# A change to a kernel

A Trainium2 kernel in raw Bass. Each change is traced through the code before it is run; then its result is given, and at the end why.

## The inputs

From the reference program:

~~~python
kernel_name = 'mk_flamingo_gated_d2_seqx_r8_6b66bd'
~~~

The reference program's inputs, by name, type and shape:

~~~text
x: float32 [8, 56, 128]
ctx_1024: float32 [8, 1500, 128]
g_xattn: float32 [2]
g_ffn: float32 [2]
L0_xattn_Wq: float32 [128, 128]
L0_xattn_bq: float32 [128]
L0_xattn_Wk: float32 [128, 128]
L0_xattn_bk: float32 [128]
L0_xattn_Wv: float32 [128, 128]
L0_xattn_bv: float32 [128]
L0_xattn_Wo: float32 [128, 128]
L0_xattn_bo: float32 [128]
L0_ffn_gate_w: float32 [128, 8]
L0_ffn_gate_b: float32 [8]
L0_ffn_w1: float32 [8, 128, 512]
L0_ffn_b1: float32 [8, 512]
L0_ffn_w2: float32 [8, 512, 128]
L0_ffn_b2: float32 [8, 128]
L1_xattn_ln_g: float32 [128]
L1_xattn_ln_b: float32 [128]
L1_xattn_cln_g: float32 [128]
L1_xattn_cln_b: float32 [128]
L1_xattn_Wq: float32 [128, 1024]
L1_xattn_Wkv: float32 [128, 128]
L1_xattn_Wo: float32 [1024, 128]
L1_xattn_Wff1: float32 [128, 1024]
L1_xattn_Wff2: float32 [512, 128]
L1_ffn_w1: float32 [512, 128]
L1_ffn_conv_w: float32 [512, 1, 3]
L1_ffn_conv_b: float32 [512]
L1_ffn_w2: float32 [128, 512]
~~~

## The kernel

This version passes the check below. Parts that the changes do not touch are left out, as marked.

~~~python
import concourse.bass as bass
from concourse import mybir
from contextlib import ExitStack
import struct
B, S, D = 8, 56, 128
NK = 1500
H = 16
KT, NT = 125, 12
NK_PAD = NK + 4
HS = H * S
HALF = HS // 2
RT = 2 * S
TOK = B * S
NTT = TOK // RT
CH, NCH = 500, 3
TPC = CH // KT
NH2 = 2 * NT
DK0, DK1 = 8, 64
NE, FF = 8, 512
FC = FF // 128
EPS = 1e-5
# ... lines 22 to 26 left out
SHUFFLED_AT, INVERTED_AT, SCALED_AT = 1, ((2, 3), (3, 4, 5, 6)), (4, 6)
# ... lines 28 to 36 stand in the diff
KV_WEIGHTS_AT = (8, 12, 17)
# ... lines 38 to 40 left out
ROUND = 12582912.0
# ... lines 42 to 44 left out
        self.rows, self.tiles = 128, HS // 128
        self.nmax = self.tiles * NCH
# ... lines 47 to 49 left out
        self.before = self.scheduled(before, banks, 2)
# ... lines 51 to 54 left out
        schedule, held, last, turn = [[] for _ in range(NH2)], {}, None, 0
# ... lines 56 to 84 left out
L1 = Layer(1, 64, 64, (7, 1),
           spread("C", 0, (0, 0, 1)) + spread("T", 0, (2, 2, 2)),
           BESIDE1 + spread("M", 1, AHEAD1, 8), BESIDE1 + spread("M", 1, placed(2, 2, 1, 1, 1, 1, 2, 1, 2, 1, 2, 1, 2, 2)),
           BESIDE1 + spread("M", 1, AHEAD1, 8))
# ... lines 89 to 92 left out
AX = mybir.AxisListType
def need(eng, sem, value):
    if isinstance(value, int) and value <= 0:
        return
    eng.wait_ge(sem, value)
# ... lines 98 to 119 left out
def build(nc, t, out):
    ctx = ExitStack()
    with ctx:
# ... lines 123 to 125 left out
        def sem(name):
            return ctx.enter_context(nc.semaphore(name))
        bank = [ctx.enter_context(nc.psum_tensor(f"bank{i}", [128, 512], fp32)) for i in range(8)]
# ... lines 129 to 131 left out
        ident = sb("ident", [128, 128])
        identb = sb("identb", [128, 128], bf16)
        ones = sb("ones", [128, 128])
# ... lines 135 to 139 left out
        tgates = sb("tgates", [128, 4])
# ... lines 141 to 151 left out
        w1 = sb("w1", [128, NE, FF])
        b1 = sb("b1", [128, NE, FC])
        w2 = sb("w2", [128, NE, FC, 128])
# ... lines 155 to 160 left out
        wff1 = sb("wff1", [128, 2 * FC, 128])
        wff2 = sb("wff2", [128, FC, 128])
        lng = sb("lng", [128, 4])
        bw1 = sb("bw1", [128, FF])
        bw2 = sb("bw2", [128, FC, 128])
        bw2t = sb("bw2t", [128, FC, 128], bf16)
        convw = sb("convw", [128, FC, 3])
        convb = sb("convb", [128, FC])
        ctxN = sb("ctxN", [KT, 2, NT, 128])
        xT = sb("xT", [128, 2, NK])
# ... lines 171 to 182 left out
        QB = sb("QB", [128, B, HS], bf16)
        QM = QB
        P = sb("P", [KT, RING_OWN, HALF])
        O2 = sb("O2", [128, H // 2, TOK])
# ... lines 187 to 196 left out
        zT = sb("zT", [128, TOK])
        hT = O2[:].rearrange("p (a c) n -> p a c n", a=2)
        bvb = rsum[:, 224:224 + RT]
# ... lines 200 to 206 stand in the diff
            return QS[:].rearrange("p b (g j q) -> p b g j q", g=4, j=4)[:, :, g, j, :]
        gates_in = halves[:, 0:2 * TOK].rearrange("p (a n) -> p a n", a=2)
        nident = P[0:64, RING_OWN - 1, 0:32].bitcast(bf16)
        def sT(c):
            return w1[:].rearrange("p e f -> p (e f)")[:, c * TOK:c * TOK + TOK]
# ... lines 212 to 237 left out
        sm1 = sb("sm1", [128, 24, NTT])
        dispT = rsum[0:NE, :]
# ... lines 240 to 254 stand in the diff
        def attention_sems(n):
# ... lines 256 to 260 left out
            return {k: sem(f"{k}_{n}") for k in names} \
                | {f"ctx_in{par}": sem(f"ctx_in{par}_{n}") for par in range(2)} \
                | ({f"{k}{par}": sem(f"{k}{par}") for k in ("khi_stacked", "klo_stacked") for par in range(2)} if n == 0 else {})
        A0, A1 = attention_sems(0), attention_sems(1)
# ... lines 265 to 268 left out
        def add_tile(unit, eng, A, b, half, t_):
# ... lines 270 to 272 left out
            else:
                need(eng, A[f"sum{half}"], (NT - 1) * b + t_ - 1)
# ... lines 275 to 286 stand in the diff
                sp.dma_start(dst, src).then_inc(s, 16)
# ... lines 288 to 321 left out
            def weights_of(step):
# ... lines 323 to 330 left out
                elif step == 1:
                    for g in range(4):
                        for lo, n, head in ((0, 24, g // 2 * 8 + g % 2 * 3), (24, 8, g // 2 * 8 + 6 + g % 2)):
                            rows, dims = slice(32 * g + lo, 32 * g + lo + n), slice(head * DK0, head * DK0 + n)
# ... lines 335 to 345 left out
                elif step == 6:
                    for j in range(2):
                        sp.dma_start(wq1[:, :, j, :], t["L1_xattn_Wq"].rearrange("d (h e) -> d h e", h=H)).then_inc(bc_in, 16)
                    for j, k in enumerate(("ln_g", "ln_b", "cln_g", "cln_b")):
                        sp.dma_start(lng[:, j:j + 1], t["L1_xattn_" + k].rearrange("(p o) -> p o", o=1)).then_inc(bc_in, 16)
                    sp.dma_start(wkv1[:], t["L1_xattn_Wkv"]).then_inc(bc_in, 16)
            def late_weights():
                for a in range(2):
                    sp.dma_start(wo1[64 * a:64 * a + 64], t["L1_xattn_Wo"].rearrange("(a k p) d -> a p k d", a=2, k=8)[a])\
# ... lines 355 to 361 stand in the diff
            def fetch_raw(b):
# ... lines 363 to 366 left out
                sp.dma_start(xT[:, b % 2], t["ctxT"][b]).then_inc(A1[f"raw_in{b % 2}"], 16)
# ... lines 368 to 376 left out
            def fetch_stats(b):
                need(sp, A1["stats_v"], STATS * (b - 2) + 1 if b >= 6 else 0)
                sp.dma_start(stats_context(b), ctx_h[b]).then_inc(A1[f"stats_in{b % 2}"], 16)
            def copy_khi(b):
                sp.wait_ge(A1["tr_evac"], NCH * (b + 1))
                sp.dma_start(low_keys(b)[0:64, 0:NK], main_keys(b)[0:64, 0:NK]).then_inc(A1[f"khi_copied{b % 3}"], 16)
# ... lines 383 to 385 left out
            fetch1(3)
# ... lines 387 to 392 stand in the diff
            fetch_stats(7)
# ... lines 394 to 396 left out
            for b in range(2, B):
# ... lines 398 to 407 stand in the diff
            def put(name, dst, value):
                nc.gpsimd.memset(dst, value).then_inc(fill, 1)
# ... lines 410 to 415 left out
            def estimate_rstd(var, r, tmp, n, width, done):
                p = slice(0, n)
                def step(ins):
                    ins.then_inc(done[0], 1)
                    done[1] += 1
                    need(pool, done[0], done[1])
                step(nc.gpsimd.tensor_tensor(r, var, powers[p, 0, 0:width], ALU.pow))
                step(nc.gpsimd.tensor_tensor(tmp, var, r, ALU.mult))
                step(nc.gpsimd.tensor_tensor(tmp, tmp, r, ALU.mult))
                step(nc.gpsimd.tensor_tensor(tmp, tmp, powers[p, 0, 0:width], ALU.mult))
# ... lines 426 to 435 stand in the diff
                estimate_rstd(st_work[0:KT, par, 2, :], stb[0:KT, b, :], st_work[0:KT, par, 3, :], KT, NT, [A1["rstd"], 6 * b])\
                    .then_inc(A1["rstd"], 1)
                need(pool, A1["rstd"], 6 * (b + 1))
            def sum_tiles(s, first, end):
                for t_ in range(first, end):
# ... lines 441 to 446 stand in the diff
                need(pool, A["max_row"], 2 * b)
# ... lines 448 to 466 left out
            pool.wait_ge(E["expert_added"], 1)
# ... lines 468 to 472 left out
            for s in range(B):
                sum_tiles(s, 1, MAX_ROWS_TILE)
# ... lines 475 to 481 stand in the diff
            def signal(ins, key="vector_chain"):
                count[key] = count.get(key, 0) + 1
                ins.then_inc(E[key], 1)
# ... lines 485 to 506 stand in the diff
            signal(nc.vector.tensor_copy(identb[:], ident[:]), "identb_ready")
            def item(A, L, kind, c, bk, b, par):
                cols = slice(c * CH, c * CH + CH)
                if kind == "K":
                    need(v, A["khi_ready"], NCH * b + c + 1)
                    need(v, A[f"klo_stacked{par}"], stacks(b - 2, par, KLO_STACKED))
                    nc.vector.scalar_tensor_tensor(klo[par][:, cols], side_bank(bk, kind, par)[:, 0:CH], bk0[:, 0:1], khi[par][:, cols],
                                                   ALU.add, ALU.subtract).then_inc(A["klo_ready"], 1)
# ... lines 515 to 600 left out
            def output_weights():
                v.wait_ge(moe_in, counts["moe_in"])
                nc.vector.tensor_scalar(bvb, ones[:, 0:RT], bv0[:, 0:1], None, ALU.mult).then_inc(E["wo0_ready"], 1)
                for j in range(4):
                    nc.vector.tensor_scalar(wo0[:, j, :], woT[:], qmask[:, j:j + 1], None, ALU.mult).then_inc(E["wo0_ready"], 1)
            def context_weights():
                v.wait_ge(bc_in, BC_IN)
# ... lines 608 to 633 stand in the diff
# ... lines 634 to 656 left out
                    if L.n == 0 and isinstance(s, int) and s == B - 1:
# ... lines 658 to 670 stand in the diff
# ... lines 671 to 714 left out
            link(nc.vector.tensor_tensor(L, L, bc(col(0)), ALU.subtract), "logit_ready")
# ... lines 716 to 732 left out
            link(nc.vector.tensor_tensor(m_, iota1[:], bc(col(5)), ALU.is_equal), "winner_ready")
# ... lines 734 to 769 left out
            def second_context():
                for c in range(NCH):
                    item(A1, L1, "C", c, C1_SECOND[c], 1, 1)
            layernorm(x, z, 2, second_context, twice=True)
# ... lines 774 to 784 stand in the diff
                signal(nc.vector.tensor_tensor(QB[0:64, 1:B, q],
                                               bank[QUERY_BANKS[h % 4]][0:64, S:TOK].rearrange("p (b q) -> p b q", b=B - 1),
# ... lines 787 to 792 left out
            query_low(H - 1)
# ... lines 794 to 863 stand in the diff
                ins.then_inc(E[key], 1)
            def item(A, L, kind, c, bk, b, par):
                cols = slice(c * CH, c * CH + CH)
                if kind == "T":
                    need(a, A["tr_done"], NCH * b + c + 1)
                    nc.scalar.copy(main_keys(b)[:, cols].rearrange("p (t k) -> p t k", t=TPC), key_rows(bk, kind, par)).then_inc(A["tr_evac"], 1)
# ... lines 870 to 881 left out
                elif kind == "V":
                    need(a, A["vproj"], NCH * b + c + 1)
                    src = side_bank(bk, kind, par)[0:KT, :].rearrange("p (m n) -> p m n", n=64)
                    dst = VS0[:, par, c * TPC:c * TPC + TPC].rearrange("p t (h k) n -> p (t h) k n", h=2)
# ... lines 886 to 889 left out
                elif kind in "RS":
                    half = "RS".index(kind)
                    lo, hi = ((0, L.split), (L.split, HS))[half]
                    need(a, A["max_row"], 2 * b + half + 1)
                    nc.scalar.copy((QS, QB)[L.n][L.spare:L.spare + 32, bass.ds(b, 1), lo:hi].rearrange("p o n -> p (o n)"),
                                   (bank[7], acc_bank[par])[half][L.spare:L.spare + 32, 0:hi - lo])\
                        .then_inc(A["max_in_q"], 1)
# ... lines 897 to 903 stand in the diff
# ... lines 904 to 907 left out
                    nc.scalar.activation(probabilities(L, k), score_bank[k % RING_S][0:KT, 0:HALF], ACT.Exp, scale=scale)\
                        .then_inc(A["exps"], 1)
# ... lines 910 to 916 left out
                    if L.n == 0 and isinstance(s, int) and s == B - 1 and k == KV_WEIGHTS_AT[2]:
# ... lines 918 to 925 stand in the diff
                        item(A, L, kind, c, bk, b, b)
            a.wait_ge(E["tok_tr"], 1)
# ... lines 928 to 930 left out
            def mask(g):
                a.wait_ge(E["q0_lo"], g + 1)
                done(nc.scalar.activation(stacked_queries(g, 0), q0(g).rearrange("p (b q) -> p b q", b=B), ACT.Identity,
                                          scale=qmask[:, 0:1]), "q0_masked")
# ... lines 935 to 1003 left out
            for kind in "RS":
# ... lines 1005 to 1025 stand in the diff
                ins.then_inc(E[key], 1)
            def tokens_transposed(src, dst):
                for i in range(NTT):
                    last = nc.tensor.transpose(dst[:, i * RT:i * RT + RT], src[:, i, :], ident[0:RT, 0:RT])
                return last
# ... lines 1031 to 1103 left out
            def values(A, L, b, par, t_):
# ... lines 1105 to 1121 left out
                for g in range(128 // L.group):
                    half, col = divmod(g * n_, HALF)
                    rows = slice(L.group * g, L.group * g + L.group)
                    p = probabilities(L, 2 * t_ + half)[:, col:col + n_]
                    last = nc.tensor.matmul(acc_bank[par][rows, 0:n_], KV[:, 1 + b % 3, t_, :], p,
                                            start=(t_ == 0), stop=(t_ == NT - 1), tile_position=(0, L.group * g),
                                            skip_group_check=True)
                last.then_inc(A["pv"], 1)
            def sums(b, par):
# ... lines 1131 to 1133 left out
                for g in range(2):
                    last = nc.tensor.matmul(bank[7][64 * g:64 * g + 64, 0:HALF], ones[0:KT, 0:64], SP[:, g, :],
                                            start=True, stop=True, tile_position=(0, 64 * g), skip_group_check=True)
                last.then_inc(A["sums_mm"], 1)
# ... lines 1138 to 1148 stand in the diff
                    scores(A, L, s, par, 1)
                for p in range(NH2):
# ... lines 1151 to 1160 left out
                    if p % 4 == 1:
                        for t_ in ((p - 5) // 2, (p - 5) // 2 + 1):
                            if t_ >= 0:
# ... lines 1164 to 1176 stand in the diff
                        nc.tensor.matmul(bank[1][:, 0:128], centred_scale, wkv1[:], start=True, stop=True, skip_group_check=True)
# ... lines 1178 to 1285 left out
            pe.wait_ge(E["zT_ready"], 3)
            for half in range(2):
                for h in range(8 * half, 8 * half + 8):
# ... lines 1289 to 1294 stand in the diff
            def query(h):
# ... lines 1296 to 1303 left out
            def negate(h):
                pe.wait_ge(E["q1_hi"], h + 1)
# ... lines 1306 to 1311 stand in the diff
                elif kind == "N":
# ... lines 1313 to 1322 left out
            def output1(i):
                pe.wait_ge(E["ff_silu"], FC)
                for k in (*range(H // 2, H // 2 + FC), *range(H // 2)):
                    if k == 0:
                        pe.wait_ge(A1["normed"], 2 * i + 2)
                    elif i == NTT - 1 and k < H // 2 and k % (H // 2 // OUT_PARTS) == 0:
# ... lines 1329 to 1370 stand in the diff
    from concourse.bass_utils import run_bass_kernel_spmd
# ... lines 1372 to 1391 left out
~~~

## The check

Each version is built for the chip and then run in the instruction-level simulator with its race detector on. The run must end, and the outputs must be finite and agree with the reference within bounds. A version can fail by a data race, a semaphore race, a deadlock, NaN or inf, wrong values, a read of memory that it has not written, or a refusal by the build. The simulator fills memory that was never written with NaN and refuses most reads of bytes that still belong to an earlier tile.

## Change 1, to the kernel above

~~~diff
--- before.py
+++ after.py
@@ -28,9 +28,12 @@
 ADDED_BY_POOL = (1, 2, 3, 4, 5)
 TRIPLE, SINGLE = 3 * S, S
 WORD_OF_ONES = struct.unpack("<f", b"\x80\x3f\x80\x3f")[0]
-OUT_AT = ((8, 10, 14), (18, 20))
-GATE_AT, GATE_BANKS = (8, 11, 14, 16), ((1, 5), (7, 5), (1, 5), (7, 5))
-WEIGHT_MEANS_AT, WEIGHT_SCALES_AT = 18, 22
+OUT_AT = ((8, 10, 14), (3, 4, 6))
+GATE_AT, GATE_BANKS = ((B - 2, 15), (B - 2, 18), (B - 2, 21), (B - 1, 0)), (0, 1)
+PARTS = (slice(0, 3), slice(3, 4))
+STATS_AT, QUANTISED_AT, LIN_AT = 8, (12, 13, 14), 15
+LIN_BANKS, TOKENS_BANK = (7, 0, 1, 5), (1, 5)
+RSTD_TILE = 4
 RING_S, RING_P, RING_OWN = 3, (8, 12), 6
 FREE_ACC = 8
 STATS_BY_EXPERT = (22, 10, 6, 10, 10, 10, 10)
@@ -200,7 +203,22 @@
         xw = P[0:RT].rearrange("p a n -> p (a n)")[:, 0:2 * NTT * 128].rearrange("p (a i d) -> p a i d", a=2, d=128)
         xwT = sb("xwT", [128, 2, TOK])
         shift_rows, centred_scale = O2[:, 7, 0:KT], O2[:, 7, 128:256]
-        uT = w2[:].rearrange("p e c d -> p (e c d)")[:, 0:2 * FC * TOK].rearrange("p (a c n) -> p a c n", a=2, c=FC)
+        def uT(a, c, part):
+            flat = (xT[:].rearrange("p a n -> p (a n)")[:, 0:FC * TOK], w1[:].rearrange("p e f -> p (e f)")[:, FC * TOK:2 * FC * TOK])[a]
+            return flat[:, c * TOK + PARTS[part].start * RT:c * TOK + PARTS[part].stop * RT]
+        def lin1_out(c, part):
+            if part == 0:
+                return bank[LIN_BANKS[c]][:, 0:PARTS[0].stop * RT]
+            return bank[1][:, c * RT:c * RT + RT]
+        def hidden_rows(i):
+            return bank[(2, 3, 4, 7)[i]][0:RT, :]
+        def hidden_columns(c, part):
+            n = (PARTS[part].stop - PARTS[part].start) * RT
+            if part == 0:
+                return bank[(6, 2)[c // 2]][:].bitcast(bf16)[:, c % 2 * n:c % 2 * n + n]
+            return bank[0][:].bitcast(bf16)[:, c * n:c * n + n]
+        def lin2_out(i):
+            return bank[3][0:RT, i * 128:i * 128 + 128] if i < NTT - 1 else bank[4][0:RT, 0:128]
         def q0(g):
             return O2[:, 4, :].bitcast(bf16)[:, g % 2 * TOK:g % 2 * TOK + TOK]
         def stacked_queries(g, j):
@@ -240,15 +258,15 @@
         moe = sb("moe", [RT, NTT, 128])
         wqs = sb("wqs", [128, 8])
         k_in, w_in, v_in, moe_in = sem("k_in"), sem("w_in"), sem("v_in"), sem("moe_in")
-        x_in, bc_in, late_in = sem("x_in"), sem("bc_in"), sem("late_in")
+        x_in, bc_in, late_in, tern_in = sem("x_in"), sem("bc_in"), sem("late_in"), sem("tern_in")
         fill = sem("fill")
         E = {k: sem(k) for k in """
             b2_done back_tr conv_centre conv_done conv_left conv_tanh dispT_ready disp_tr
-            expert_added expert_out ff_proj ff_silu ff_tanh final_done gate_exp hidden_ready hqT_even
-            hqT_odd hq_clipped hq_ready hq_rounded hq_tr identb_ready lin1_done lin2_done logit_ready
+            expert_added expert_out ff_proj ff_silu ff_tanh final_done gate_exp hidden_ready hqT_ready
+            hq_clipped hq_ready hq_rounded hq_tr identb_ready lin1_done lin2_done logit_ready
             logits_done out1_done q0_hi q0_lo q0_masked q0_proj q0_stacked qm_zero qm0 qm1 qm2 qm3 q1_first q1_first_hi q1_first_lo q1_hi q1_lo_act q1_lo_dve q1_negated q1_proj nident_ready
             rstd_ready rstd_step silu_done tanh_ready tok_tr up_done var_ready vector_chain wabs_ready
-            winner_ready wmean_done lin1_ready lin2_ready wo0_done wo0_ready xq_ready xwT_ready xw_ready xw_tr
+            winner_ready wmean_done wmean_read wo0_done wo0_ready xq_ready xwT_ready xw_ready xw_tr
             zT_ready z_ready kv_scaled kv_weights kv_copied
             """.split()}
         out_done = sem("out_done")
@@ -275,12 +293,9 @@
             a = probabilities(L1, 2 * t_ + half)
             other = probabilities(L1, half) if t_ == 1 else SP[:, half, :]
             unit.tensor_tensor(SP[:, half, :], a, other, ALU.add).then_inc(A[f"sum{half}"], 1)
-        h2 = O2[0:RT, 0:5, :].rearrange("p a n -> p (a n)")[:, 0:NTT * FF].rearrange("p (i f) -> p i f", i=NTT)
+        h2 = ctxN[0:RT].rearrange("p a t d -> p (a t d)")[:, 0:NTT * FF].rearrange("p (i f) -> p i f", i=NTT)
         q2 = QS[0:RT, 0:3, :].rearrange("p a n -> p (a n)")[:, 0:NTT * FF].rearrange("p (i f) -> p i f", i=NTT)
-        def hqT(c):
-            return QB[:, 0:2, :].rearrange("p a n -> p (a n)")[:, c * TOK:c * TOK + TOK]
-        def hq_bank(c):
-            return bank[(0, 1, 6, 7)[c]][:].bitcast(bf16)[:, 0:TOK]
+        hqT = QB[:, 0:2, :].rearrange("p a n -> p (a n)")[:, 0:FC * TOK].rearrange("p (c n) -> p c n", c=FC)
         @block.sync
         def _(sp):
             def load(dst, src, s, key):
@@ -355,7 +370,6 @@
                         .then_inc(late_in, 16)
                 for dst, src in ((wff1, t["L1_xattn_Wff1"].rearrange("d (c n) -> d c n", n=128)),
                                  (wff2, t["L1_xattn_Wff2"].rearrange("(c p) d -> p c d", p=128)),
-                                 (bw1, t["bw1T"]), (bw2, t["bw2T"].rearrange("(c p) d -> p c d", p=128)),
                                  (convw, t["L1_ffn_conv_w"].rearrange("(c p) o k -> p c (o k)", p=128)),
                                  (convb, t["L1_ffn_conv_b"].rearrange("(c p) -> p c", p=128))):
                     sp.dma_start(dst[:], src).then_inc(late_in, 16)
@@ -387,6 +401,8 @@
             sp.wait_ge(A0["scores"], NH2 * B)
             fetch_stats(4)
             fetch_stats(5)
+            sp.dma_start(bw1[:], t["bw1T"]).then_inc(tern_in, 16)
+            sp.dma_start(bw2[:], t["bw2T"].rearrange("(c p) d -> p c d", p=128)).then_inc(tern_in, 16)
             fetch_raw(2)
             copy_khi(0)
             fetch_stats(6)
@@ -398,10 +414,12 @@
                 if b + 2 < B:
                     fetch_raw(b + 2)
                 copy_khi(b)
-            sp.wait_ge(E["final_done"], NTT)
-            sp.dma_start(out.rearrange("(n b) s d -> (b s) n d", b=2), x[:]).then_inc(out_done, 16)
-            sp.wait_ge(out_done, 16)
-        BC_IN, LATE_IN = 16 * (2 + 4 + 1), 16 * (2 + 6)
+            rows = out.rearrange("(n b) s d -> (b s) n d", b=2)
+            for part, ts in enumerate(PARTS):
+                sp.wait_ge(E["final_done"], ts.stop)
+                sp.dma_start(rows[:, ts], x[:, ts]).then_inc(out_done, 16)
+            sp.wait_ge(out_done, 32)
+        BC_IN, LATE_IN = 16 * (2 + 4 + 1), 16 * (2 + 4)
         filled = {}
         @block.gpsimd
         def _(pool):
@@ -426,10 +444,10 @@
                 step(nc.gpsimd.tensor_tensor(tmp, tmp, powers[p, 1, 0:width], ALU.add))
                 return nc.gpsimd.tensor_tensor(r, r, tmp, ALU.mult)
             token_steps = [E["rstd_step"], 0]
-            def token_rstd(k):
-                row = [sm1[0:RT, i, :] for i in range(5)]
+            def token_rstd(k, ts=slice(0, NTT)):
+                row = [sm1[0:RT, i, ts] for i in range(5)]
                 pool.wait_ge(E["var_ready"], k + 1)
-                estimate_rstd(row[2], row[4], row[3], RT, NTT, token_steps).then_inc(E["rstd_ready"], 1)
+                estimate_rstd(row[2], row[4], row[3], RT, ts.stop - ts.start, token_steps).then_inc(E["rstd_ready"], 1)
                 pool.wait_ge(E["rstd_ready"], k + 1)
             def context_rstd(b, par):
                 need(pool, A1["stats_v"], STATS * (b + 1))
@@ -441,6 +459,8 @@
                     add_tile(nc.gpsimd, pool, A1, s, 0, t_)
                     if t_ in ADDED_BY_POOL:
                         add_tile(nc.gpsimd, pool, A1, s, 1, t_)
+                    if s == B - 1 and t_ == RSTD_TILE:
+                        token_rstd(3, PARTS[0])
                 need(pool, A1["sum0"], (NT - 1) * s + end - 1)
             def max_rows(A, b):
                 pool.wait_ge(A["max_final"], b + 1)
@@ -475,7 +495,7 @@
                 if s + 1 < B:
                     max_rows(A1, s + 1)
                 sum_tiles(s, MAX_ROWS_TILE, NT)
-            token_rstd(3)
+            token_rstd(4, PARTS[1])
         @block.vector
         def _(v):
             count = {}
@@ -485,22 +505,26 @@
             def link(ins, key="vector_chain"):
                 signal(ins, key)
                 v.wait_ge(E[key], count[key])
-            def layernorm(src, dst, k, meanwhile=None, twice=False):
-                for i in range(NTT):
+            def statistics(src, ts, factor, guard):
+                for i in range(ts.start, ts.stop):
                     last = nc.vector.bn_stats(st6[0:RT, i, :], src[:, i, :])
                 link(last)
-                for i in range(NTT):
+                for i in range(ts.start, ts.stop):
                     last = nc.vector.bn_aggr(sm1[0:RT, 0:2, i], st6[0:RT, i, :])
                 link(last)
-                factor, guard = (1.0 + EPS, EPS * EPS) if twice else (1.0, EPS)
-                link(nc.vector.tensor_scalar(sm1[0:RT, 2, :], sm1[0:RT, 1, :], factor, guard, ALU.mult, ALU.add), "var_ready")
-                if meanwhile:
-                    meanwhile()
+                link(nc.vector.tensor_scalar(sm1[0:RT, 2, ts], sm1[0:RT, 1, ts], factor, guard, ALU.mult, ALU.add), "var_ready")
+            def normalised(src, dst, k, ts):
                 v.wait_ge(E["rstd_ready"], k + 1)
-                for i in range(NTT):
+                for i in range(ts.start, ts.stop):
                     last = nc.vector.tensor_scalar(dst[:, i, :], src[:, i, :], sm1[0:RT, 0, i:i + 1], sm1[0:RT, 4, i:i + 1],
                                                    ALU.subtract, ALU.mult)
                 link(last, "z_ready")
+            def layernorm(src, dst, k, meanwhile=None, twice=False):
+                every = slice(0, NTT)
+                statistics(src, every, *((1.0 + EPS, EPS * EPS) if twice else (1.0, EPS)))
+                if meanwhile:
+                    meanwhile()
+                normalised(src, dst, k, every)
             signal(nc.vector.memset(QM[:].rearrange("p b n -> p (b n)").bitcast(fp32), 0.0), "qm_zero")
             v.wait_ge(x_in, counts["x_in"])
             layernorm(x, z, 0)
@@ -608,26 +632,104 @@
                 nc.vector.tensor_scalar(centred_scale, ident[:], -1.0 / D, lng[:, 2:3], ALU.add, ALU.mult).then_inc(E["kv_scaled"], 1)
                 nc.vector.tensor_scalar(shift_rows, ones[:, 0:KT], lng[:, 3:4], None, ALU.mult).then_inc(E["kv_scaled"], 1)
             def weight_means():
-                v.wait_ge(late_in, LATE_IN)
+                v.wait_ge(tern_in, 32)
                 for k, w in enumerate((bw1[:], bw2[:].rearrange("p c d -> p (c d)"))):
                     signal(nc.vector.tensor_reduce(wqs[:, k:k + 1], w, AX.X, ALU.add, apply_absolute_value=True), "wabs_ready")
             def weight_scales():
                 v.wait_ge(E["wmean_done"], 1)
-                link(nc.vector.tensor_scalar(wqs[:, 2:4], bank[1][:, 0:2], 1.0 / (D * FF), EPS, ALU.mult, ALU.max))
+                link(nc.vector.tensor_scalar(wqs[:, 2:4], bank[1][:, 0:2], 1.0 / (D * FF), EPS, ALU.mult, ALU.max), "wmean_read")
                 link(nc.vector.reciprocal(wqs[:, 4:6], wqs[:, 2:4]))
             def ternary(k):
                 w = (bw1[:], bw2[:].rearrange("p c d -> p (c d)"))[k]
                 link(nc.vector.tensor_scalar(w, w, wqs[:, 4 + k:5 + k], ROUND, ALU.mult, ALU.add))
                 link(nc.vector.tensor_scalar(w, w, ROUND, 1.0, ALU.subtract, ALU.min))
                 if k == 0:
-                    link(nc.vector.tensor_scalar(w, w, -1.0, wqs[:, 2:3], ALU.max, ALU.mult), "lin1_ready")
+                    link(nc.vector.tensor_scalar(w, w, -1.0, wqs[:, 2:3], ALU.max, ALU.mult))
                 else:
-                    link(nc.vector.tensor_scalar(bw2t[:].rearrange("p c d -> p (c d)"), w, -1.0, None, ALU.max), "lin2_ready")
+                    link(nc.vector.tensor_scalar(bw2t[:].rearrange("p c d -> p (c d)"), w, -1.0, None, ALU.max))
             def gate(c):
                 v.wait_ge(E["ff_tanh"], c + 1)
-                e1, hb, gb = gates_in[:, c % 2, :], *(bank[i][:, 0:TOK] for i in GATE_BANKS[c])
+                e1, hb, gb = gates_in[:, c % 2, :], *(bank[i][:, 0:TOK] for i in GATE_BANKS)
                 link(nc.vector.scalar_tensor_tensor(e1, e1, 1.0, gb, ALU.add, ALU.mult))
                 link(nc.vector.scalar_tensor_tensor(sT(c), e1, 0.5, hb, ALU.mult, ALU.mult), "ff_silu")
+            def token_statistics(part):
+                ts = PARTS[part]
+                v.wait_ge(E["out1_done"], part + 1)
+                link(nc.vector.scalar_tensor_tensor(x[:, ts], bank[0][0:RT, ts.start * 128:ts.stop * 128].rearrange("p (i d) -> p i d", d=128),
+                                                    tgates[0:RT, 1:2], x[:, ts], ALU.mult, ALU.add))
+                statistics(x, ts, 1.0, EPS)
+            def row_scale(inv, ts):
+                link(nc.vector.tensor_scalar(inv, inv, EPS, 1.0 / 127.0, ALU.max, ALU.mult))
+                link(nc.vector.reciprocal(sm1[0:RT, 20, ts], inv))
+            def token_maxima(part):
+                ts = PARTS[part]
+                normalised(x, z, 3 + part, ts)
+                link(nc.vector.tensor_reduce(sm1[0:RT, 21, ts], z[:, ts], AX.X, ALU.max, apply_absolute_value=True))
+                row_scale(sm1[0:RT, 21, ts], ts)
+            def token_rounded(part):
+                for i in range(PARTS[part].start, PARTS[part].stop):
+                    last = nc.vector.tensor_scalar(z[:, i], z[:, i], sm1[0:RT, 20, i:i + 1], ROUND, ALU.mult, ALU.add)
+                link(last)
+            def token_clipped(part):
+                ts = PARTS[part]
+                link(nc.vector.tensor_scalar(z[:, ts], z[:, ts], ROUND, 127.0, ALU.subtract, ALU.min))
+                for i in range(ts.start, ts.stop):
+                    last = nc.vector.tensor_scalar(moe[:, i], z[:, i], -128.0, sm1[0:RT, 21, i:i + 1], ALU.max, ALU.mult)
+                link(last, "xq_ready")
+            def batches(a):
+                return a.rearrange("p (b q) -> p b q", q=S)
+            def conv_left(c, part):
+                v.wait_ge(E["conv_centre"], FC * part + c + 1)
+                hb, d = batches(lin1_out(c, part)), batches(uT(0, c, part))
+                signal(nc.vector.scalar_tensor_tensor(d[:, :, 1:S], hb[:, :, 0:S - 1], convw[:, c, 0:1], d[:, :, 1:S],
+                                                      ALU.mult, ALU.add), "conv_left")
+            def conv_right(c, part):
+                v.wait_ge(E["conv_left"], FC * part + c + 1)
+                hb, d = batches(lin1_out(c, part)), batches(uT(0, c, part))
+                signal(nc.vector.scalar_tensor_tensor(d[:, :, 0:S - 1], hb[:, :, 1:S], convw[:, c, 2:3],
+                                                      d[:, :, 0:S - 1], ALU.mult, ALU.add), "conv_done")
+            def silu(c, part):
+                v.wait_ge(E["conv_tanh"], FC * part + c + 1)
+                ts = PARTS[part]
+                signal(nc.vector.scalar_tensor_tensor(sT(c)[:, ts.start * RT:ts.stop * RT], uT(1, c, part), 1.0, uT(0, c, part), ALU.add, ALU.mult),
+                       "silu_done")
+            def near_tail(p):
+                if p == STATS_AT:
+                    token_statistics(0)
+                elif p in QUANTISED_AT:
+                    (token_maxima, token_rounded, token_clipped)[QUANTISED_AT.index(p)](0)
+                if LIN_AT + 3 <= p < LIN_AT + 3 + FC:
+                    conv_left(p - LIN_AT - 3, 0)
+                if LIN_AT + 4 <= p < LIN_AT + 4 + FC:
+                    conv_right(p - LIN_AT - 4, 0)
+            def hidden_maxima(part):
+                ts = PARTS[part]
+                inv = sm1[0:RT, 22, ts]
+                for i in range(ts.start, ts.stop):
+                    v.wait_ge(E["back_tr"], i + 1)
+                    last = nc.vector.tensor_reduce(sm1[0:RT, 22, i:i + 1], hidden_rows(i), AX.X, ALU.max, apply_absolute_value=True)
+                link(last)
+                link(nc.vector.tensor_scalar(inv, inv, 0.5, None, ALU.mult))
+                row_scale(inv, ts)
+                sc = sm1[0:RT, 20, ts]
+                link(nc.vector.tensor_scalar(sc, sc, 0.5, None, ALU.mult))
+            def hidden_rounded(part):
+                ts = PARTS[part]
+                for i in range(ts.start, ts.stop + 1):
+                    if i < ts.stop:
+                        signal(nc.vector.tensor_scalar(h2[:, i], hidden_rows(i), sm1[0:RT, 20, i:i + 1], ROUND, ALU.mult, ALU.add),
+                               "hq_rounded")
+                    if i > ts.start:
+                        v.wait_ge(E["hq_rounded"], i)
+                        signal(nc.vector.tensor_scalar(h2[:, i - 1], h2[:, i - 1], ROUND + 127.0, ROUND - 128.0, ALU.min, ALU.max),
+                               "hq_clipped")
+                link(nc.vector.tensor_scalar(sm1[0:RT, 23, ts], sm1[0:RT, 22, ts], wqs[0:RT, 6:7], None, ALU.mult))
+            def final(part):
+                ts = PARTS[part]
+                v.wait_ge(E["lin2_done"], part + 1)
+                for i in range(ts.start, ts.stop):
+                    signal(nc.vector.scalar_tensor_tensor(x[:, i, :], lin2_out(i), sm1[0:RT, 23, i:i + 1],
+                                                          x[:, i, :], ALU.mult, ALU.add), "final_done")
             def step(A, L, s, par):
                 for p in range(NH2):
                     if L.n == 0 and s > 0 and p == SHUFFLED_AT:
@@ -658,13 +760,10 @@
                         parts = [(b, k) for b in range(2) for k in range(NT + 1)]
                         for b, k in parts[p * len(parts) // NH2:(p + 1) * len(parts) // NH2]:
                             stats1(b, k)
+                    if L.n == 1 and (s, p - 1) in GATE_AT:
+                        gate(GATE_AT.index((s, p - 1)))
                     if L.n == 1 and s == B - 1:
-                        if p == WEIGHT_MEANS_AT:
-                            weight_means()
-                        elif p == WEIGHT_SCALES_AT:
-                            weight_scales()
-                        elif p - 1 in GATE_AT:
-                            gate(GATE_AT.index(p - 1))
+                        near_tail(p)
                     t_, odd = divmod(p - 3, 2)
                     if L.n == 1 and odd == 0 and t_ >= 1 and t_ not in ADDED_BY_POOL:
                         add_tile(nc.vector, v, A, s, 1, t_)
@@ -774,11 +873,18 @@
             for c in range(NCH):
                 low_half(1, c)
             signal(nc.vector.tensor_scalar(nident, identb[0:64, 0:64], -1.0, None, ALU.mult), "nident_ready")
+            weight_means()
             for half in range(2):
                 v.wait_ge(E["q1_first_hi"], half + 1)
                 cols = slice(half * HALF, half * HALF + HALF)
                 signal(nc.vector.tensor_tensor(QB[0:64, 0, cols], bank[2 + half][0:64, 0:HALF], QS[0:64, 0, cols], ALU.subtract),
                        "q1_first_lo")
+                if half == 0:
+                    weight_scales()
+                    ternary(0)
+                    ternary(1)
+                    signal(nc.vector.memset(wqs[:, 7:8], -ROUND))
+                    link(nc.vector.tensor_scalar(wqs[:, 6:7], wqs[:, 3:4], tgates[:, 3:4], None, ALU.mult))
             def query_low(h):
                 v.wait_ge(E["q1_hi"], h + 1)
                 q = slice(h * S, h * S + S)
@@ -794,70 +900,29 @@
             for s in range(B):
                 step(A1, L1, s, s % 2)
             add_tile(nc.vector, v, A1, B - 1, 1, NT - 1)
+            for c in range(FC):
+                silu(c, 0)
             for half in range(2):
                 for part in (2 * half, 2 * half + 1):
                     invert(B - 1, part)
                 scale(B - 1, 1, 2 * half, 2 * half + 2)
-            ternary(0)
-            v.wait_ge(E["out1_done"], 1)
-            link(nc.vector.scalar_tensor_tensor(x[:], bank[0][0:RT, :].rearrange("p (i d) -> p i d", i=NTT), tgates[0:RT, 1:2],
-                                                x[:], ALU.mult, ALU.add))
-            layernorm(x, z, 3, lambda: ternary(1))
-            def row_scale(inv):
-                link(nc.vector.tensor_scalar(inv, inv, EPS, 1.0 / 127.0, ALU.max, ALU.mult))
-                link(nc.vector.reciprocal(sm1[0:RT, 20, :], inv))
-                return sm1[0:RT, 20, :]
-            inv = sm1[0:RT, 21, :]
-            link(nc.vector.tensor_reduce(inv, z[:], AX.X, ALU.max, apply_absolute_value=True))
-            sc = row_scale(inv)
-            for i in range(NTT):
-                last = nc.vector.tensor_scalar(z[:, i], z[:, i], sc[:, i:i + 1], ROUND, ALU.mult, ALU.add)
-            link(last)
-            link(nc.vector.tensor_scalar(z[:], z[:], ROUND, 127.0, ALU.subtract, ALU.min))
-            for i in range(NTT):
-                last = nc.vector.tensor_scalar(moe[:, i], z[:, i], -128.0, inv[:, i:i + 1], ALU.max, ALU.mult)
-            link(last, "xq_ready")
+            hidden_maxima(0)
+            token_statistics(1)
+            hidden_rounded(0)
+            token_maxima(1)
+            token_rounded(1)
+            token_clipped(1)
             for c in range(FC + 1):
                 if c < FC:
-                    v.wait_ge(E["conv_centre"], c + 1)
-                    hb, d = (a.rearrange("p (b q) -> p b q", b=B) for a in (bank[2 + c][:, 0:TOK], uT[:, 0, c, :]))
-                    signal(nc.vector.scalar_tensor_tensor(d[:, :, 1:S], hb[:, :, 0:S - 1], convw[:, c, 0:1], d[:, :, 1:S],
-                                                          ALU.mult, ALU.add), "conv_left")
+                    conv_left(c, 1)
                 if c > 0:
-                    hb, d = (a.rearrange("p (b q) -> p b q", b=B) for a in (bank[1 + c][:, 0:TOK], uT[:, 0, c - 1, :]))
-                    v.wait_ge(E["conv_left"], c)
-                    signal(nc.vector.scalar_tensor_tensor(d[:, :, 0:S - 1], hb[:, :, 1:S], convw[:, c - 1, 2:3],
-                                                          d[:, :, 0:S - 1], ALU.mult, ALU.add), "conv_done")
+                    conv_right(c - 1, 1)
             for c in range(FC):
-                v.wait_ge(E["conv_tanh"], c + 1)
-                signal(nc.vector.scalar_tensor_tensor(sT(c), uT[:, 1, c, :], 1.0, uT[:, 0, c, :], ALU.add, ALU.mult),
-                       "silu_done")
-            link(nc.vector.memset(wqs[:, 7:8], -ROUND))
-            inv = sm1[0:RT, 22, :]
-            for i in range(NTT):
-                v.wait_ge(E["back_tr"], i + 1)
-                last = nc.vector.tensor_reduce(inv[:, i:i + 1], bank[2 + i][0:RT, :], AX.X, ALU.max, apply_absolute_value=True)
-            link(last)
-            link(nc.vector.tensor_scalar(inv, inv, 0.5, None, ALU.mult))
-            sc = row_scale(inv)
-            link(nc.vector.tensor_scalar(sc, sc, 0.5, None, ALU.mult))
-            for i in range(NTT + 1):
-                if i < NTT:
-                    signal(nc.vector.tensor_scalar(h2[:, i], bank[2 + i][0:RT, :], sc[:, i:i + 1], ROUND, ALU.mult, ALU.add),
-                           "hq_rounded")
-                if i > 0:
-                    v.wait_ge(E["hq_rounded"], i)
-                    signal(nc.vector.tensor_scalar(h2[:, i - 1], h2[:, i - 1], ROUND + 127.0, ROUND - 128.0, ALU.min, ALU.max),
-                           "hq_clipped")
-            link(nc.vector.tensor_scalar(wqs[:, 6:7], wqs[:, 3:4], tgates[:, 3:4], None, ALU.mult))
-            link(nc.vector.tensor_scalar(sm1[0:RT, 23, :], sm1[0:RT, 22, :], wqs[0:RT, 6:7], None, ALU.mult))
-            for c in range(1, FC, 2):
-                v.wait_ge(E["hq_tr"], c + 1)
-                signal(nc.vector.tensor_copy(hqT(c), hq_bank(c)), "hqT_odd")
-            v.wait_ge(E["lin2_done"], 1)
-            for i in range(NTT):
-                signal(nc.vector.scalar_tensor_tensor(x[:, i, :], bank[2][0:RT, i * 128:i * 128 + 128], sm1[0:RT, 23, i:i + 1],
-                                                      x[:, i, :], ALU.mult, ALU.add), "final_done")
+                silu(c, 1)
+            final(0)
+            hidden_maxima(1)
+            hidden_rounded(1)
+            final(1)
         @block.scalar
         def _(a):
             def done(ins, key):
@@ -897,7 +962,22 @@
             def gate(c):
                 a.wait_ge(E["ff_proj"], c + 1)
                 need(a, E["ff_silu"], c - 1)
-                done(nc.scalar.activation(gates_in[:, c % 2, :], bank[GATE_BANKS[c][1]][:, 0:TOK], ACT.Tanh, scale=0.5), "ff_tanh")
+                done(nc.scalar.activation(gates_in[:, c % 2, :], bank[GATE_BANKS[1]][:, 0:TOK], ACT.Tanh, scale=0.5), "ff_tanh")
+            def quantised_tokens(part):
+                ts = PARTS[part]
+                a.wait_ge(E["tok_tr"], 4 + part)
+                done(nc.scalar.copy(zT[:, ts.start * RT:ts.stop * RT], bank[TOKENS_BANK[part]][:, 0:(ts.stop - ts.start) * RT]), "zT_ready")
+            def centre(part, c):
+                a.wait_ge(E["lin1_done"], FC * part + c + 1)
+                done(nc.scalar.activation(uT(0, c, part), lin1_out(c, part), ACT.Identity, bias=convb[:, c:c + 1],
+                                          scale=convw[:, c, 1:2]), "conv_centre")
+            def conv_tanh(part, c):
+                a.wait_ge(E["conv_done"], FC * part + c + 1)
+                done(nc.scalar.activation(uT(1, c, part), uT(0, c, part), ACT.Tanh, scale=0.5), "conv_tanh")
+            def hidden_whole(part):
+                for i in range(PARTS[part].start, PARTS[part].stop):
+                    a.wait_ge(E["hq_clipped"], i + 1)
+                    done(nc.scalar.activation(q2[:, i], h2[:, i], ACT.Identity, bias=wqs[0:RT, 7:8]), "hq_ready")
             def step(A, L, scale, s, par):
                 for k in range(NH2):
                     need(a, A["scores"], NH2 * s + k + 1)
@@ -918,8 +998,15 @@
                         a.wait_ge(E["kv_weights"], 1)
                         done(nc.scalar.copy(wkv[:], bank[1][:, 0:128]), "kv_copied")
                         done(nc.scalar.copy(bkv[:], bank[1][0:KT, 128:256]), "kv_copied")
-                    if L.n == 1 and s == B - 1 and k - 1 in GATE_AT:
-                        gate(GATE_AT.index(k - 1))
+                    if L.n == 1 and (s, k - 1) in GATE_AT:
+                        gate(GATE_AT.index((s, k - 1)))
+                    if L.n == 1 and s == B - 1:
+                        if k == LIN_AT + 1:
+                            quantised_tokens(0)
+                        elif LIN_AT + 2 <= k < LIN_AT + 2 + FC:
+                            centre(0, k - LIN_AT - 2)
+                        if LIN_AT + 5 <= k < NH2:
+                            conv_tanh(0, k - LIN_AT - 5)
             def prepare(A, L, places):
                 for items in places:
                     for kind, c, b, bk, _ in items:
@@ -1005,21 +1092,22 @@
                 item(A1, L1, kind, 0, 7, 0, 0)
             for s in range(B):
                 step(A1, L1, DK1 ** -0.5, s, s % 2)
-            a.wait_ge(E["tok_tr"], 4)
-            done(nc.scalar.copy(zT[:], bank[0][:, 0:TOK]), "zT_ready")
+            for c in range(NH2 - LIN_AT - 5, FC):
+                conv_tanh(0, c)
+            hidden_whole(0)
+            near, far = (slice(ts.start * RT, ts.stop * RT) for ts in PARTS)
+            for k in range(2):
+                a.wait_ge(E["hq_tr"], k + 1)
+                done(nc.scalar.copy(hqT[:, 2 * k:2 * k + 2, near],
+                                    bank[(6, 2)[k]][:].bitcast(bf16)[:, 0:2 * near.stop].rearrange("p (c n) -> p c n", c=2)), "hqT_ready")
+            quantised_tokens(1)
             for c in range(FC):
-                a.wait_ge(E["lin1_done"], c + 1)
-                done(nc.scalar.activation(uT[:, 0, c, :], bank[2 + c][:, 0:TOK], ACT.Identity, bias=convb[:, c:c + 1],
-                                          scale=convw[:, c, 1:2]), "conv_centre")
+                centre(1, c)
             for c in range(FC):
-                a.wait_ge(E["conv_done"], c + 1)
-                done(nc.scalar.activation(uT[:, 1, c, :], uT[:, 0, c, :], ACT.Tanh, scale=0.5), "conv_tanh")
-            for i in range(NTT):
-                a.wait_ge(E["hq_clipped"], i + 1)
-                done(nc.scalar.activation(q2[:, i], h2[:, i], ACT.Identity, bias=wqs[0:RT, 7:8]), "hq_ready")
-            for c in range(0, FC, 2):
-                a.wait_ge(E["hq_tr"], c + 1)
-                done(nc.scalar.copy(hqT(c), hq_bank(c)), "hqT_even")
+                conv_tanh(1, c)
+            hidden_whole(1)
+            a.wait_ge(E["hq_tr"], 3)
+            done(nc.scalar.copy(hqT[:, :, far], bank[0][:].bitcast(bf16)[:, 0:FC * RT].rearrange("p (c n) -> p c n", c=FC)), "hqT_ready")
         @block.tensor
         def _(pe):
             def done(ins, key):
@@ -1138,11 +1226,45 @@
             def gate(c):
                 if c == 0:
                     pe.wait_ge(late_in, LATE_IN)
-                    pe.wait_ge(A1["normed"], B - 1)
+                    pe.wait_ge(A1["max_taken"], L1.nmax * B)
                 else:
                     pe.wait_ge(E["ff_silu"], c)
-                nc.tensor.matmul(bank[GATE_BANKS[c][0]][:, 0:TOK], wff1[:, c, :], zT[:], start=True, stop=True)
-                done(nc.tensor.matmul(bank[GATE_BANKS[c][1]][:, 0:TOK], wff1[:, FC + c, :], zT[:], start=True, stop=True), "ff_proj")
+                nc.tensor.matmul(bank[GATE_BANKS[0]][:, 0:TOK], wff1[:, c, :], zT[:], start=True, stop=True)
+                done(nc.tensor.matmul(bank[GATE_BANKS[1]][:, 0:TOK], wff1[:, FC + c, :], zT[:], start=True, stop=True), "ff_proj")
+            def quantised_tokens(part):
+                pe.wait_ge(E["xq_ready"], part + 1)
+                for k, i in enumerate(range(PARTS[part].start, PARTS[part].stop)):
+                    last = nc.tensor.transpose(bank[TOKENS_BANK[part]][:, k * RT:k * RT + RT], moe[:, i, :], ident[0:RT, 0:RT])
+                done(last, "tok_tr")
+            def lin1(part, c):
+                ts = PARTS[part]
+                pe.wait_ge(E["zT_ready"], 4 + part)
+                done(nc.tensor.matmul(lin1_out(c, part), bw1[:, c * 128:c * 128 + 128], zT[:, ts.start * RT:ts.stop * RT],
+                                      start=True, stop=True, skip_group_check=True), "lin1_done")
+            def hidden_back(part):
+                for c in range(FC):
+                    pe.wait_ge(E["silu_done"], FC * part + c + 1)
+                    for i in range(PARTS[part].start, PARTS[part].stop):
+                        last = nc.tensor.transpose(hidden_rows(i)[:, c * 128:c * 128 + 128], sT(c)[:, i * RT:i * RT + RT], ident[:])
+                        if c == FC - 1:
+                            done(last, "back_tr")
+            def hidden_again(part):
+                ts = PARTS[part]
+                pe.wait_ge(E["hq_ready"], ts.stop)
+                for c in range(FC):
+                    for k, i in enumerate(range(ts.start, ts.stop)):
+                        last = nc.tensor.transpose(hidden_columns(c, part)[:, k * RT:k * RT + RT], q2[:, i, c * 128:c * 128 + 128],
+                                                   identb[0:RT, 0:RT])
+                    if part == 0 and c % 2 == 1 or c == FC - 1:
+                        done(last, "hq_tr")
+            def lin2(part):
+                ts = PARTS[part]
+                pe.wait_ge(E["hqT_ready"], 2 + part)
+                for i in range(ts.start, ts.stop):
+                    for c in range(FC):
+                        last = nc.tensor.matmul(lin2_out(i), hqT[:, c, i * RT:i * RT + RT], bw2t[:, c, :],
+                                                start=(c == 0), stop=(c == FC - 1), skip_group_check=True)
+                done(last, "lin2_done")
             def attend(A, L, s, par, output):
                 if isinstance(s, int) and s == 0:
                     scores(A, L, s, par, 0)
@@ -1164,13 +1286,13 @@
                                 values(A, L, s, par, t_)
                             elif s > 0:
                                 values(A, L, s - 1, 1 - par, NT + t_)
+                    if L.n == 1 and (s, p) in GATE_AT:
+                        gate(GATE_AT.index((s, p)))
                     if L.n == 1 and s == B - 1:
-                        if p == WEIGHT_SCALES_AT - 1:
-                            pe.wait_ge(E["wabs_ready"], 2)
-                            pe.wait_ge(E["ff_silu"], FC - 1)
-                            done(nc.tensor.matmul(bank[1][:, 0:2], ones[:], wqs[:, 0:2], start=True, stop=True), "wmean_done")
-                        elif p in GATE_AT:
-                            gate(GATE_AT.index(p))
+                        if p == LIN_AT:
+                            quantised_tokens(0)
+                        elif LIN_AT < p <= LIN_AT + FC:
+                            lin1(0, p - LIN_AT - 1)
                     if L.n == 0 and isinstance(s, int) and s == B - 1 and p == KV_WEIGHTS_AT[1]:
                         pe.wait_ge(E["kv_scaled"], 2)
                         need(pe, A["max_taken"], L.nmax * B)
@@ -1289,6 +1411,9 @@
                     last = nc.tensor.matmul(bank[2 + half][:, h % 8 * S:h % 8 * S + S], wq1[:, h].rearrange("p a n -> p (a n)"), zT[:, 0:S],
                                             start=True, stop=True)
                 done(last, "q1_first")
+                if half == 0:
+                    pe.wait_ge(E["wabs_ready"], 2)
+                    done(nc.tensor.matmul(bank[1][:, 0:2], ones[:], wqs[:, 0:2], start=True, stop=True), "wmean_done")
             pe.wait_ge(A1["v_ready"], 2 * NCH)
             for c in range(NCH):
                 item(A1, L1, "T", c, T1_SECOND[c], None, 1, 1)
@@ -1306,6 +1431,7 @@
                 done(nc.tensor.matmul(bank[QUERY_BANKS[h % 4]][0:64, S:TOK], nident, QS[0:64, 1:B, h * S:h * S + S],
                                       start=False, stop=True, skip_group_check=True), "q1_negated")
             pe.wait_ge(E["nident_ready"], 1)
+            pe.wait_ge(E["wmean_read"], 1)
             for kind, c in first_queries():
                 if kind == "Q":
                     query(c)
@@ -1329,42 +1455,26 @@
                         pe.wait_ge(A1["normed"], 2 * i + 2 + k // (H // 2 // OUT_PARTS))
                     lhsT = O2[:, k, i * RT:i * RT + RT] if k < H // 2 else sT(k - H // 2)[:, i * RT:i * RT + RT]
                     rhs = wo1[:, k, :] if k < H // 2 else wff2[:, k - H // 2, :]
-                    last = nc.tensor.matmul(bank[0][0:RT, i * 128:i * 128 + 128], lhsT, rhs, start=(i == 0 and k == H // 2),
+                    last = nc.tensor.matmul(bank[0][0:RT, i * 128:i * 128 + 128], lhsT, rhs, start=(i in (0, NTT - 1) and k == H // 2),
                                             stop=(k == H // 2 - 1), skip_group_check=True)
-                if i == NTT - 1:
+                if i >= NTT - 2:
                     done(last, "out1_done")
             for s in range(B):
                 attend(A1, L1, s, s % 2, output1)
+            pe.wait_ge(E["conv_done"], FC)
             sums(B - 1, 1)
-            output1(NTT - 2)
+            need(pe, A1["exps"], NH2 * B)
+            hidden_back(0)
             output1(NTT - 1)
-            pe.wait_ge(E["xq_ready"], 1)
-            done(tokens_transposed(moe, bank[0]), "tok_tr")
-            pe.wait_ge(E["zT_ready"], 4)
-            pe.wait_ge(E["lin1_ready"], 1)
+            pe.wait_ge(A1["normed"], B + 1)
+            hidden_again(0)
+            quantised_tokens(1)
             for c in range(FC):
-                done(nc.tensor.matmul(bank[2 + c][:, 0:TOK], bw1[:, c * 128:c * 128 + 128], zT[:], start=True, stop=True), "lin1_done")
-            pe.wait_ge(E["conv_done"], FC)
-            for c in range(FC):
-                pe.wait_ge(E["silu_done"], c + 1)
-                for i in range(NTT):
-                    last = nc.tensor.transpose(bank[2 + i][0:RT, c * 128:c * 128 + 128], sT(c)[:, i * RT:i * RT + RT], ident[:])
-                    if c == FC - 1:
-                        done(last, "back_tr")
-            for i in range(NTT):
-                pe.wait_ge(E["hq_ready"], i + 1)
-                for c in range(FC):
-                    last = nc.tensor.transpose(hq_bank(c)[:, i * RT:i * RT + RT], q2[:, i, c * 128:c * 128 + 128],
-                                               identb[0:RT, 0:RT])
-                    if i == NTT - 1:
-                        done(last, "hq_tr")
-            pe.wait_ge(E["lin2_ready"], 1)
-            for c in range(FC):
-                pe.wait_ge(E[("hqT_even", "hqT_odd")[c % 2]], c // 2 + 1)
-                for i in range(NTT):
-                    last = nc.tensor.matmul(bank[2][0:RT, i * 128:i * 128 + 128], hqT(c)[:, i * RT:i * RT + RT],
-                                            bw2t[:, c, :], start=(i == 0 and c == 0), stop=(c == FC - 1), skip_group_check=True)
-            done(last, "lin2_done")
+                lin1(1, c)
+            lin2(0)
+            hidden_back(1)
+            hidden_again(1)
+            lin2(1)
 def kernel(**inputs):
     import numpy as np
     import concourse.bacc as bacc
~~~

### Trace

1. The diff, in order.
   - Constants: `OUT_AT[1]` gains a third place. Gates move to (6,15), (6,18), (6,21), (7,0) on banks 0 and 1. `PARTS` splits the four token tiles 3+1.
   - Views: `uT` moves from `w2` to `xT` (first half) and `w1[1792:3584]` (second half). New bank maps cover `lin1_out`, `hidden_rows`, `hidden_columns` and `lin2_out`.
   - Semaphores: `tern_in`, `hqT_ready` and `wmean_read` come in; `hqT_even`, `hqT_odd`, `lin1_ready` and `lin2_ready` go.
   - `h2` moves from `O2` to `ctxN`; `hqT` becomes a 3-D view of `QB`.
   - Sync: `bw1` and `bw2` are loaded earlier, and the output leaves in two DMAs.
   - Pool: `token_rstd` runs per part, part 0 at tile 4 of batch 7.
   - Vector, ACT and PE: the tail becomes per-part helpers. The ternary weight work moves beside the first queries.

2. Load counts. `late_in` receives 2 loads of `wo1` and 4 others, and `LATE_IN` is 16*6 = 96. `tern_in` receives two DMAs, and `weight_means` waits for the full 32, so no partial count is used. `out_done` reaches 32 from two DMAs, guarded by `final_done` 3 and 4. These close.

3. Is the ternary work ordered? Vector signals `wabs_ready` twice. PE waits for 2 and writes `bank[1][:, 0:2]`. Vector waits for `wmean_done` 1 and signals `wmean_read`. PE waits for that before `first_queries()`. The `T1_SECOND` transposes lie between `wmean_done` and that wait. Their banks are left out, so freedom from bank 1 is not shown.

4. Does the new PE wait close a cycle? PE now stops after half 0 for `wabs_ready` 2, and Vector gives it only after `low_half(1, c)`. If `low_half(1, c)` needed batch 1's T transposes, which PE issues after this loop, the result would be a deadlock. Its body is left out. The T copy on ACT takes all of `main_keys(b)[:, cols]` through a `p t k` view of a bank, which would suit padded 2-byte transposes of rows already split into high and low. In that case `low_half` comes before T. The printed lines establish neither order, so this remains a risk and not a finding.

5. The gates. PE gate 0 at (6,15) waits for `max_taken` 21*8 = 168. The printed `placed(...)` sums to 21 over 14 places, one batch's 21 maxima; the places of batch 7's are left out. Vector runs gate c one slot later. Gate 3 at (7,0) is finished by Vector at p=1. `output1` waits for `ff_silu` 4, and if `OUT_AT` is used as p its first call is at p=3. ACT reuses a half of `gates_in` after `need(a, E["ff_silu"], c - 1)`. Other users of `halves` are left out.

6. Part 0, in slots of step 7. `output1(2)` waits for `normed` 6, which batch 5 supplies, and `i >= NTT - 2` makes `out1_done` 1. Vector p=8 reads bank 0 columns 0:384 and makes `var_ready` 4. Pool at tile 4 makes `rstd_ready` 4. Vector p=12, 13, 14 ends with `xq_ready` 1. PE p=15 transposes into bank 1 and `tok_tr` becomes 4. ACT k=16 makes `zT_ready` 4. PE p=16..19 runs lin1, ACT k=17..20 the centre, Vector p=18..21 the left taps and p=19..22 the right, ACT k=20..23 the tanh. `range(NH2 - LIN_AT - 5, FC)` is range(4,4), so no tanh is repeated. Each consumer comes no earlier than its producer, so there is no cycle here.

7. Banks for part 0. lin1 uses 7, 0, 1 and 5. Bank 7's inversion reads and bank 0's statistics read precede `xq_ready` on Vector. Bank 1 is read by ACT before `zT_ready`. Bank 5 was already a gate bank in step 7 from p=8, after `FREE_ACC`. PE then waits for `conv_done` 4 before `sums(B - 1, 1)` overwrites bank 7, which follows all centre and tap reads. This closes.

8. Banks 2, 3 and 4 held scores; `need(pe, A1["exps"], NH2 * B)` is 192, so their readers are done before `hidden_back(0)`. `output1(3)` writes bank 0 columns 384:512 with `start` at k=8. By the Trainium skill's PSUM page that clears the bits of the whole bank, not its data. Columns 0:384 are already consumed, so clearing is harmless.

9. Do `sT` writes overtake reads? `silu(c, 0)` overwrites columns 0:336, which `output1(0..2)` read before `out1_done` 1. `output1(3)` reads columns 336:448, and these change only in `silu(c, 1)`, after `out1_done` 2. This closes.

10. Tail order. Vector: silu 0, invert and scale batch 7, `hidden_maxima(0)`, `token_statistics(1)`, `hidden_rounded(0)`, tokens 1. PE: sums, `hidden_back(0)`, `output1(3)`, wait `normed` 9, `hidden_again(0)`, `quantised_tokens(1)`. PE's `hq_ready` 3 needs Vector's rounding, which needs `back_tr` 3 and `out1_done` 2, already issued. ACT: `hidden_whole(0)`, the `hq_tr` 1 and 2 copies, then `zT_ready` 5. Pool's `token_rstd(4, ...)` consumes `var_ready` 5. No loop closes.

11. The `hq_tr` counts: part 0 signals at c=1 and c=3, part 1 at c=3, giving 3. `hqT_ready` reaches 2, then 3, matching `2 + part`. `hq_rounded` waits are 1, 2, 3 and then 4. `back_tr` is 3 and then 4.

12. Late banks. Banks 6 and 2 hold the part 0 columns, 672 bf16 each, inside the 1024 that fit a bank. Bank 6 is guarded by `normed` 9; bank 2 by `hq_ready` 3. `lin2(0)` uses bank 3, with groups completed one after another, so each `start` clears only finished sums. `lin1(1, c)` puts 4*112 columns in bank 1 after `conv_done` 4. `hidden_back(1)` takes bank 7 after the inversion, through `silu_done`. Bank 0 for `hidden_again(1)` follows statistics 1. `lin2(1)` uses bank 4, read before `hq_ready` 3.

13. SBUF views. `uT`'s first half ends at 1792 of 3000 in `xT`, and batch 7's raw context is projected before step 7. `w1[1792:3584]` fits in 4096. `h2` takes 2048 of 3072 columns of `ctxN`. `q2` and `hqT` lie in batches 0 to 2 of `QS` and `QB`, whose last queries are batch 7's. Whether another layer-1 view shares the upper part of `w1`, or any earlier view shares `bw1` or `bw2`, is left out.

14. The constants `wqs[:, 7:8]` and `wqs[:, 6:7]` are finished by a `vector_chain` wait before any `hq_clipped`, so ACT's bias and Vector's scale are ready. `bw2t` precedes `xq_ready`, hence lin2.

15. Weighing. Every printed semaphore count, bank handover and part boundary closes. The open risks are the `wabs_ready` wait against `low_half(1, c)` (a deadlock if T is needed first), then bank 1 among `T1_SECOND`, then hidden aliases. The riskiest printed access is sums of batch 7 over lin1's bank 7, closed by `pe.wait_ge(E["conv_done"], FC)`. The forecast is a pass, with a deadlock as the leading alternative.

Verdict before the run: it passes the check (chance of passing: 66 in 100).

### Result

The version failed with a data race.

~~~text
PsumBankConflict: PSUM bank conflict (core 0): Activation READ(bank1) and the earlier PE WRITE(bank1) both use PSUM bank 1, partitions 0-31, and nothing orders them: the earlier instruction is PE instruction #2879 and engine Activation is only synchronized with PE instructions through #2876.
Prior Instruction I-9039 :  PE Matmult wait:S[zT_ready]>=5 out=[dt.float32@bank1_set+336:[[512, 128], [1, 112]]] in=[dt.float32@zT_set+336:[[448, 128], [1, 112]], dt.float32@bw1_set+384:[[512, 128], [1, 128]]] start_tensor_calc=True stop_tensor_calc=True tile_size=(128, 128) tile_position=(0, 0)  update:S[lin1_done]++1
Current Instruction I-4767 : ACT Activation wait:S[lin1_done]>=5 out=[dt.float32@xT_set+336:[[3000, 128], [1, 112]]] in=[dt.float32@bank1_set:[[512, 128], [1, 112]], dt.float32@convb_set:[[4, 128], [1, 1]], dt.float32@convw_set+1:[[12, 128], [1, 1]], 0] func=ActivationFunctionType.Identity  update:S[conv_centre]++1
~~~

## Trying a fix

Activation instruction I-4767 reads bank 1 columns 0:112 under `lin1_done` 5; Matmult I-9039 (PE #2879), `lin1(1, 3)`, writes columns 336:448 of that bank. The wait covers PE only through #2876, the first of four part-1 matmuls. Part 0 has a bank per c, but the added `return bank[1][:, c * RT:c * RT + RT]` puts all four chunks in one, while `centre` still waits for `FC * part + c + 1`. Step 12 checked only that bank's handover. Disjoint columns still collide within a bank, so the first read needs `lin1_done` 8. `conv_left` repeats the slip: at `conv_centre` 5 Vector reads bank 1 while ACT may read it for the next chunk; it needs 8. Banks for four separate chunks would disturb the other tail handovers, so the waits are mended.

~~~diff
--- before.py
+++ after.py
@@ -680,5 +680,5 @@
                 return a.rearrange("p (b q) -> p b q", q=S)
             def conv_left(c, part):
-                v.wait_ge(E["conv_centre"], FC * part + c + 1)
+                v.wait_ge(E["conv_centre"], FC * (part + 1) if part else c + 1)
                 hb, d = batches(lin1_out(c, part)), batches(uT(0, c, part))
                 signal(nc.vector.scalar_tensor_tensor(d[:, :, 1:S], hb[:, :, 0:S - 1], convw[:, c, 0:1], d[:, :, 1:S],
@@ -969,5 +969,5 @@
                 done(nc.scalar.copy(zT[:, ts.start * RT:ts.stop * RT], bank[TOKENS_BANK[part]][:, 0:(ts.stop - ts.start) * RT]), "zT_ready")
             def centre(part, c):
-                a.wait_ge(E["lin1_done"], FC * part + c + 1)
+                a.wait_ge(E["lin1_done"], FC * (part + 1) if part else c + 1)
                 done(nc.scalar.activation(uT(0, c, part), lin1_out(c, part), ACT.Identity, bias=convb[:, c:c + 1],
                                           scale=convw[:, c, 1:2]), "conv_centre")
~~~

All four part-1 matmuls now finish before ACT reads bank 1, and all four ACT reads before Vector's. No cycle arises: PE issues the four `lin1(1, c)` without waiting for `centre`, and ACT issues its four `centre(1, c)` without waiting for `conv_left`. Both counts reach 8 exactly, and part 0 keeps its old counts. The remaining risk is a later fault in the tail or in an alias on a left-out line; the printed later bank handovers close. Chance of passing: 82 in 100.

The patched version passed the check.

The run confirms that the two waits cure the reported conflict; the patched version was not run on a chip, and the `conv_left` wait was not tested alone. Given up is part 1's overlap of matmul, centring and left taps. One reason was false: "Banks for four separate chunks would disturb the other tail handovers". After `zT_ready` 5 and through `silu_done`, the printed waits leave banks 0, 5 and 7 usable beside bank 1, one bank for each chunk.

## Why change 1 failed

The deciding rule, from the message and the Trainium skill's PSUM page, is that two engines need order per bank and quadrant, so disjoint columns do not help. Before the change, lin1 wrote `bank[2 + c][:, 0:TOK]`, one bank per c, so a wait for c + 1 matmuls covered each write to the bank about to be read.

A chip can be harmed where the two accesses overlap in time: by that page a TensorE write meeting a ScalarE read in one bank and quadrant raises `PSUM_COLLISION`, and the reader mostly gets wrong data.

The trace in hindsight. Step 12 reached the very place and passed it: "`lin1(1, c)` puts 4*112 columns in bank 1 after `conv_done` 4". It never set the four writes against the readers that start after the first.

Step 15's claim that every printed bank handover closes is therefore false. ACT's next `centre` beside Vector's `conv_left(c, 1)` was a second unordered pair on that bank, and the skill page counts two reads as a collision too; no run reported it. The deadlock that step 4 left open did not occur: the patched version keeps that `wabs_ready` order and passed, so it was no fault.

To carry over. When a change packs several matmul outputs into disjoint columns of one PSUM bank, check every access to that bank against each access by another engine that an early semaphore count releases, reads against reads included, by bank and quadrant and not by column.
